# Third `pt` staging buffer for the Q/K split parts, paid for by a single-buffered `r` and gate scratch overlaid on it

A Trainium2 kernel in raw Bass, reviewed for correctness before it was run.

## The reference

~~~python
import numpy as np
import jax
import jax.numpy as jnp
def _softmax(x, axis=-1):
    return jax.nn.softmax(x, axis=axis)
def _gelu(x):
    return jax.nn.gelu(x, approximate=True)
def _silu(x):
    return jax.nn.silu(x)
def _sigmoid(x):
    return jax.nn.sigmoid(x)
def _layernorm(x, axis=-1, eps=1e-05):
    m = jnp.mean(x, axis=axis, keepdims=True)
    v = jnp.var(x, axis=axis, keepdims=True)
    return (x - m) / jnp.sqrt(v + eps)
def _scatter_add(tgt, idx, src, axis=0):
    return tgt.at[idx].add(src)
def _segment_sum(src, seg, n):
    return jax.ops.segment_sum(src, seg, n)
kernel_name = 'mk_adaln_d1_jaxref_r4_254cea'
def setup_inputs(seed: int=0):
    np.random.seed(seed)
    _w = jnp.asarray
    def _L0_attn_setup():
        import jax, jax.numpy as jnp
        import numpy as np
        D = 256
        H = 16
        HD = D // H
        B = 2
        T = 512
        def _apply_rotary(x, rope):
            x1, x2 = (x[..., ::2], x[..., 1::2])
            sin, cos = (rope[..., ::2], rope[..., 1::2])
            return jnp.concatenate([x1 * cos - x2 * sin, x1 * sin + x2 * cos], axis=-1)
        key = jax.random.key(seed)
        k0, k1, k2 = jax.random.split(key, 3)
        s = 1.0 / np.sqrt(D)
        return {'x': jax.random.normal(k0, (B, T, D), dtype=jnp.float32), 'qkv_w': jax.random.normal(k1, (D, 3 * D), dtype=jnp.float32) * s, 'qkv_b': jnp.zeros((3 * D,), dtype=jnp.float32), 'out_w': jax.random.normal(k2, (D, D), dtype=jnp.float32) * s, 'out_b': jnp.zeros((D,), dtype=jnp.float32)}
    _L0_attn_in = _L0_attn_setup()
    def _L0_ffn_setup():
        import jax, jax.numpy as jnp
        import numpy as np
        B, S, H = (1, 512, 256)
        E = 16
        I = 192
        TOPK = 4
        G = 4
        TOPK_G = 2
        SCALE = 2.5
        N_SHARED = 1
        def _route(x, gate_w, gate_bias):
            n = x.shape[0]
            logits = jnp.einsum('nh,eh->ne', x.astype(jnp.float32), gate_w)
            scores = jax.nn.sigmoid(logits)
            sb = scores + gate_bias
            gs = sb.reshape(n, G, E // G)
            group_scores = jnp.sum(jax.lax.top_k(gs, 2)[0], axis=-1)
            _, gidx = jax.lax.top_k(group_scores, TOPK_G)
            gmask = jnp.sum(jax.nn.one_hot(gidx, G, dtype=sb.dtype), axis=1)
            emask = jnp.repeat(gmask, E // G, axis=-1)
            masked = jnp.where(emask > 0, sb, -jnp.inf)
            _, tidx = jax.lax.top_k(masked, TOPK)
            w = jnp.take_along_axis(scores, tidx, axis=1)
            w = w / (jnp.sum(w, axis=-1, keepdims=True) + 1e-20)
            return (tidx, w * SCALE)
        key = jax.random.key(seed)
        ks = jax.random.split(key, 9)
        def rn(k, shape, scale=0.02):
            return jax.random.normal(k, shape, dtype=jnp.float32) * scale
        return dict(hidden_states=jax.random.normal(ks[0], (B, S, H), dtype=jnp.float32), gate_w=rn(ks[1], (E, H)), gate_bias=jax.random.normal(ks[2], (E,), dtype=jnp.float32) * 0.1, w1=rn(ks[3], (E, I, H)), w2=rn(ks[4], (E, H, I)), w3=rn(ks[5], (E, I, H)), ws1=rn(ks[6], (I * N_SHARED, H)), ws2=rn(ks[7], (H, I * N_SHARED)), ws3=rn(ks[8], (I * N_SHARED, H)))
    _L0_ffn_in = _L0_ffn_setup()
    _L0_c = _w((lambda *s: np.random.randn(*s).astype(np.float32) * 0.05)(4, 256))
    _L0_wmod = _w((lambda *s: np.random.randn(*s).astype(np.float32) * 0.05)(256, 6 * 256) * 256 ** (-0.5))
    _d = {'L0_attn_x': _L0_attn_in['x'], 'L0_attn_qkv_w': _L0_attn_in['qkv_w'], 'L0_attn_qkv_b': _L0_attn_in['qkv_b'], 'L0_attn_out_w': _L0_attn_in['out_w'], 'L0_attn_out_b': _L0_attn_in['out_b'], 'L0_ffn_gate_w': _L0_ffn_in['gate_w'], 'L0_ffn_gate_bias': _L0_ffn_in['gate_bias'], 'L0_ffn_w1': _L0_ffn_in['w1'], 'L0_ffn_w2': _L0_ffn_in['w2'], 'L0_ffn_w3': _L0_ffn_in['w3'], 'L0_ffn_ws1': _L0_ffn_in['ws1'], 'L0_ffn_ws2': _L0_ffn_in['ws2'], 'L0_ffn_ws3': _L0_ffn_in['ws3'], 'L0_c': _L0_c, 'L0_wmod': _L0_wmod}
    _x0 = _d['L0_attn_x']
    _d['L0_attn_x'] = jax.random.normal(jax.random.fold_in(jax.random.key(seed), 1), (4, 2048, 256), dtype=_x0.dtype)
    del _x0
    return _d
def reference(L0_attn_x, L0_attn_qkv_w, L0_attn_qkv_b, L0_attn_out_w, L0_attn_out_b, L0_ffn_gate_w, L0_ffn_gate_bias, L0_ffn_w1, L0_ffn_w2, L0_ffn_w3, L0_ffn_ws1, L0_ffn_ws2, L0_ffn_ws3, L0_c, L0_wmod):
    def _L0_attn_ref(x, qkv_w, qkv_b, out_w, out_b):
        import jax, jax.numpy as jnp
        import numpy as np
        D = 256
        H = 16
        HD = D // H
        B = 2
        T = 512
        def _apply_rotary(x, rope):
            x1, x2 = (x[..., ::2], x[..., 1::2])
            sin, cos = (rope[..., ::2], rope[..., 1::2])
            return jnp.concatenate([x1 * cos - x2 * sin, x1 * sin + x2 * cos], axis=-1)
        Bx, Tx, Dm = x.shape
        qkv = (x @ qkv_w + qkv_b).reshape(Bx, Tx, 3, H, HD).transpose(2, 0, 3, 1, 4)
        q, k, v = (qkv[0], qkv[1], qkv[2])
        inv_freq = 1.0 / 10000.0 ** (jnp.arange(0, HD, 2, dtype=jnp.float32) / HD)
        t = jnp.arange(Tx, dtype=jnp.float32)
        freqs = t[:, None] * inv_freq[None, :]
        rope = jnp.concatenate([jnp.sin(freqs), jnp.cos(freqs)], axis=-1)
        q = _apply_rotary(q, rope)
        k = _apply_rotary(k, rope)
        scale = HD ** (-0.5)
        scores = jnp.einsum('bhqd,bhkd->bhqk', q, k) * scale
        causal_mask = jnp.triu(jnp.ones((Tx, Tx), dtype=bool), 1)
        scores = jnp.where(causal_mask, -jnp.inf, scores)
        attn = jax.nn.softmax(scores, axis=-1)
        out = jnp.einsum('bhqk,bhkd->bhqd', attn, v)
        out = out.transpose(0, 2, 1, 3).reshape(Bx, Tx, Dm)
        return out @ out_w + out_b
    def _L0_ffn_ref(hidden_states, gate_w, gate_bias, w1, w2, w3, ws1, ws2, ws3):
        import jax, jax.numpy as jnp
        import numpy as np
        B, S, H = (1, 512, 256)
        E = 16
        I = 192
        TOPK = 4
        G = 4
        TOPK_G = 2
        SCALE = 2.5
        N_SHARED = 1
        def _route(x, gate_w, gate_bias):
            n = x.shape[0]
            logits = jnp.einsum('nh,eh->ne', x.astype(jnp.float32), gate_w)
            scores = jax.nn.sigmoid(logits)
            sb = scores + gate_bias
            gs = sb.reshape(n, G, E // G)
            group_scores = jnp.sum(jax.lax.top_k(gs, 2)[0], axis=-1)
            _, gidx = jax.lax.top_k(group_scores, TOPK_G)
            gmask = jnp.sum(jax.nn.one_hot(gidx, G, dtype=sb.dtype), axis=1)
            emask = jnp.repeat(gmask, E // G, axis=-1)
            masked = jnp.where(emask > 0, sb, -jnp.inf)
            _, tidx = jax.lax.top_k(masked, TOPK)
            w = jnp.take_along_axis(scores, tidx, axis=1)
            w = w / (jnp.sum(w, axis=-1, keepdims=True) + 1e-20)
            return (tidx, w * SCALE)
        b, s, h = hidden_states.shape
        x = hidden_states.reshape(-1, h)
        tidx, tw = _route(x, gate_w, gate_bias)
        n = x.shape[0]
        combine = jnp.zeros((n, E), x.dtype).at[jnp.arange(n)[:, None], tidx].add(tw)
        g = jnp.einsum('nh,eih->nei', x, w1)
        u = jnp.einsum('nh,eih->nei', x, w3)
        hact = jax.nn.silu(g) * u * combine[:, :, None]
        y = jnp.einsum('nei,ehi->nh', hact, w2)
        shared = jnp.einsum('ni,hi->nh', jax.nn.silu(x @ ws1.T) * (x @ ws3.T), ws2)
        return (y + shared).reshape(b, s, h)
    x = L0_attn_x
    mod = (_silu(L0_c) @ L0_wmod).reshape(L0_c.shape[0], 6, 1, -1)
    sa, ca, ga, sb, cb, gb = (mod[:, 0], mod[:, 1], mod[:, 2], mod[:, 3], mod[:, 4], mod[:, 5])
    ga = (2 * (ga >= 0) - 1) * jnp.maximum(jnp.abs(ga), 0.25)
    gb = (2 * (gb >= 0) - 1) * jnp.maximum(jnp.abs(gb), 0.25)
    h = _layernorm(x, axis=-1) * (1 + ca) + sa
    x = x + ga * _L0_attn_ref(h, L0_attn_qkv_w, L0_attn_qkv_b, L0_attn_out_w, L0_attn_out_b)
    h = _layernorm(x, axis=-1) * (1 + cb) + sb
    x = x + gb * _L0_ffn_ref(h, L0_ffn_gate_w, L0_ffn_gate_bias, L0_ffn_w1, L0_ffn_w2, L0_ffn_w3, L0_ffn_ws1, L0_ffn_ws2, L0_ffn_ws3)
    return x
_drawn_inputs = setup_inputs
def setup_inputs(seed=0):
    import zlib
    import numpy as np
    out = dict(_drawn_inputs(seed))
    spreads = {'L0_attn_qkv_b': (0.0, 0.306), 'L0_attn_out_b': (0.0, 0.34)}
    factors = {'L0_ffn_gate_w': 8.0,
     'L0_ffn_gate_bias': 8.0,
     'L0_ffn_w1': 8.0,
     'L0_ffn_w2': 8.0,
     'L0_ffn_w3': 8.0,
     'L0_ffn_ws1': 8.0,
     'L0_ffn_ws2': 8.0,
     'L0_ffn_ws3': 8.0}
    for name, (base, spread) in spreads.items():
        noise = np.random.default_rng([zlib.crc32(name.encode()), seed]).standard_normal(out[name].shape)
        drawn = base * np.exp(spread * noise) if base else spread * noise
        out[name] = jnp.asarray(drawn.astype(out[name].dtype))
    for name, factor in factors.items():
        out[name] = (out[name] * factor).astype(out[name].dtype)
    return out
~~~

## The kernel before

This version passed the check below.

Parts that the change does not touch are left out, as marked.

~~~python
from contextlib import ExitStack
import numpy as np
import concourse.bass as bass
from concourse import mybir
F32 = mybir.dt.float32
I32 = mybir.dt.int32
U32 = mybir.dt.uint32
BF16 = mybir.dt.bfloat16
ALU = mybir.AluOpType
ACT = mybir.ActivationFunctionType
AX = mybir.AxisListType
B, T, D, H, HD = 4, 2048, 256, 16, 16
N = B * T
NT = N // 128
E, I, G = 16, 192, 4
IH = I - 128
NE = E + 1
TOPK = 4
PARTS = 2
FIRST = (0, 32)
TILES = (32, 32)
MT = max(TILES)
NI = tuple(n * TOPK + E - 1 for n in TILES)
BIG = 1e30
EPS = 1e-5
XT, PT_, NP, XI, YG, RB, XQ, YO, OS = 3, 2, 9, 5, 3, 8, 6, 3, 3
OWN = 5
STEPS = [(c, kt) for c in range(4) for kt in range(4 * c + 4)]
W_PARTS = ((0, 3), (3, 6), (6, 9), (9, 12), (12, 15), (15, NE))
ROUTE_SLOTS = 167
LOADS = [(z, 64 * odd + row, odd, k, n) for odd in (0, 1)
         for z, row, k, n in ((0, 0, 0, 2), (0, 32, 0, 2), (1, 0, 0, 1), (1, 16, 0, 1), (1, 32, 1, 1), (1, 48, 1, 1))]
LOADS += [(z, 64 - 64 * odd + row, odd, k, 1) for odd in (0, 1) for z, row, k in ((0, 0, 2), (0, 16, 0), (1, 0, 0), (1, 16, 2))]
NL = len(LOADS)
class Arena:
    def __init__(self, nc, at, end=None):
        self.nc, self.at, self.end = nc, at, end
    def __call__(self, name, shape, dt):
        size = (int(np.prod(shape[1:])) * (2 if dt == BF16 else 4) + 31) // 32 * 32
        assert self.end is None or self.at + size <= self.end, name
        t = self.nc.alloc_sbuf_tensor_at(name, shape, dt, offset=self.at)
        self.at += size
        return t
class Sems(dict):
    def __init__(self, nc, ctx):
        self.nc, self.ctx = nc, ctx
    def __missing__(self, name):
        self[name] = self.ctx.enter_context(self.nc.semaphore(name))
        return self[name]
class Once:
    def __init__(self, eng):
        self.eng, self.seen = eng, {}
    def wait_ge(self, sem, value):
        if self.seen.get(sem.num, 0) < value:
            self.eng.wait_ge(sem, value)
            self.seen[sem.num] = value
class Order:
    def __init__(self):
        self.items, self.nth = [], {}
    def __call__(self, name, *at):
        seen = self.nth.setdefault(name, {})
        seen[at] = len(seen) + 1
# ... lines 63 to 376 left out
def program(nc, x, wqk, wv, bqk, bv, wo, ob, gw, gbias, w13, w2, cT, wmod, ropec, ropes, consts, fconst, out):
    def scratch(name, shape, dt=F32):
        return nc.dram_tensor(name, shape, dt, kind="Internal").ap()
# ... lines 380 to 388 left out
    with ExitStack() as ctx:
        s = Sems(nc, ctx)
        PB = ctx.enter_context(nc.psum_tensor("PB", [128, 8, 512], F32))
        A = Arena(nc, (int(nc.sbuf_base) + 31) // 32 * 32)
# ... lines 393 to 403 left out
        L = A("L", [128, NT, 16], F32)
# ... lines 405 to 410 left out
        FC = MT + NI[0] + 1 + 1 + 2 * E
        fc_s = A("fc_s", [128, FC], F32)
        osb = A("osb", [128, OS, 512], F32)
        d16 = A("d16", [128, 2, 16], F32)
        r16 = A("r16", [128, 2, 16], F32)
        rden = A("rden", [128, 2, 512], F32)
        xin = A("xin", [128, XI, 256], F32)
        xo = A("xo", [128, 2, 256], F32)
        h2t = A("h2t", [128, 3, 256], F32)
        lT = A("lT", [128, 2, 128], F32)
        gaB = A("gaB", [128, 256], F32)
        modB = A("modB", [128, 2, 256], F32)
        st6f = A("st6f", [128, 2, 6], F32)
        mvf = A("mvf", [128, 2, 2], F32)
        vef = A("vef", [128, 2], F32)
        rsf = A("rsf", [128, 2], F32)
        Rsg, Rsb, Rrk, Rcm, Rsa = (A(f"R{n}", [128, MT, 16], F32) for n in ("sg", "sb", "rk", "cm", "sa"))
        Rselb = A("Rselb", [128, MT, 16], BF16)
        Rwsum = A("Rwsum", [128, MT], F32)
        cnt, ntile, zidx, zpad = (A(f"R{n}", [128, 16], F32) for n in ("cnt", "ntile", "zidx", "zpad"))
        cend = A("cend", [128, 2, 16], F32)
        zidu = A("zidu", [128, PARTS, 16], U32)
        utri = A("utri", [128, 128], BF16)
        onesb = A("onesb", [128, 128], BF16)
        qo_at = A.at
        QO = A("QO", [128, 3, 4, T], BF16)
        ko_at = A.at
        KO = A("KO", [128, 3, 4, T], BF16)
        v_at = A.at
        V = A("V", [128, 2, 16, 68], F32)
        P = A("P", [128, NP, 2, 512], F32)
        ON = A("ON", [128, 2, T], F32)
        assert A.at <= int(nc.sbuf_usable_end)
        set2 = 2 * 4 * T * 2
        pools = [Arena(nc, nh_end, qo_at), Arena(nc, v_at + 16 * 68 * 4, int(nc.sbuf_usable_end))]
        one = 4 * T * 2
        late_pools = [Arena(nc, qo_at + one, qo_at + set2), Arena(nc, ko_at + one, ko_at + set2)]
        def A_(name, shape, dt, pools=pools):
            size = (int(np.prod(shape[1:])) * (2 if dt == BF16 else 4) + 31) // 32 * 32
            pool = next(p for p in [*pools, *late_pools] if p.at + size <= p.end)
            return pool(name, shape, dt)
        pt = [A_(f"pt{w}", [128, 3, 4, 512], BF16, late_pools) for w in range(PT_)]
        ta = A_("ta", [128, 2, 512], F32, late_pools)
        tb = A_("tb", [128, 2, 512], F32, late_pools)
        r = A_("r", [128, 2, 4, 512], F32)
        pe_at = next(p.at for p in pools if p.at + 16384 <= p.end)
        pe_ = A_("pe_", [128, 2, 4, 512], F32)
        wm_s = nc.alloc_sbuf_tensor_at("wm_s", [128, 2, 1536], F32, offset=pe_at)
        graw = nc.alloc_sbuf_tensor_at("graw", [4, 4, 256], F32, offset=pe_at + 12288)
        vst = A_("vst", [128, 2, 4, 4, 68], F32)
        xt = A_("xt", [128, XT, 4, 256], F32)
        xn = A_("xn", [128, 2, 4, 256], F32)
        hT = A_("hT", [128, 2, 2, 512], F32)
        rC = A_("rC", [128, T], F32)
        rS = A_("rS", [128, T], F32)
        cT_s = A_("cT_s", [128, 2, 4], F32)
        ce = A_("ce", [128, 2, 4], F32)
        cd = A_("cd", [128, 2, 4], F32)
        cr = A_("cr", [128, 2, 4], F32)
        sc = A_("sc", [128, 2, 4], F32)
        cons = A_("cons", [128, 2, 128], F32)
        gneg = A_("gneg", [4, 2, 256], F32)
        gsg = A_("gsg", [4, 2, 256], F32)
        wqk_s = A_("wqk_s", [128, 2, 512], F32)
        wv_s = A_("wv_s", [128, 2, 256], F32)
        bqk_s = A_("bqk_s", [128, 4], F32)
        bv_s = A_("bv_s", [128, 2], F32)
        bvB = A_("bvB", [128, 2, 128], F32)
        st6 = A_("st6", [128, 2, 4, 6], F32)
        mv = A_("mv", [128, 2, 4, 2], F32)
        ve = A_("ve", [128, 2, 4], F32)
        rstd = A_("rstd", [128, 2, 4], F32)
        assert ko_at - qo_at == 32 * 2 * I * 4 and NE <= 32
        W13 = nc.alloc_sbuf_tensor_at("W13", [128, 2, 32, 2 * I], F32, offset=qo_at)
        w_end = NE * 2 * I * 4
        xq3 = nc.alloc_sbuf_tensor_at("xq", [128, 3, 256], F32, offset=ko_at + w_end)
        xT = nc.alloc_sbuf_tensor_at("xT", [128, 2, 2, 128], F32, offset=ko_at + w_end + 3 * 256 * 4)
        assert w_end + 5 * 256 * 4 <= set2
        A.at = qo_at + w_end
        W2 = [A("W20", [128, NE, 256], F32)]
        GB = A("GB", [128, 4, 256], F32)
        assert A.at <= ko_at
        A.at = ko_at + w_end + 5 * 256 * 4
        W2.append(A("W21", [128, NE, 256], F32))
        assert A.at <= v_at
        A.at = v_at
        sl = A("sl", [128, 2, 256], F32)
        haT = A("haT", [128, 2, 2, 128], F32)
        yo2 = A("yo", [128, 2, 256], F32)
        ws = A("ws", [128, 2, 2, 2 * I], F32)
        yg = A("yg", [128, YG, 4, 256], F32)
        xq6 = A("xq6", [128, XQ - 3, 256], F32)
        W2S = [x[:, :, :].rearrange("p a (b c) -> p (a b) c", c=256) for x in (osb, rden)]
        yo = [yo2[:, 0], yo2[:, 1], mx[:, :, :, :].rearrange("p j t k -> p (j t k)")]
        xq = [*(xq3[:, k] for k in range(3)), *(xq6[:, k] for k in range(XQ - 3))]
        acc = A("acc", [128, MT, 256], F32)
        assert A.at <= int(nc.sbuf_usable_end)
        flat = {n: t[:, :, :].rearrange("p t e -> p (t e)") for n, t in (("sg", Rsg), ("rk", Rrk), ("sa", Rsa))}
        hs = [flat["sg"][:, 0:256], flat["sg"][:, 256:512], flat["rk"][:, 0:256]]
# ... lines 510 to 635 left out
        def _(sync):
# ... lines 637 to 639 left out
            def load_x(c):
                sync.dma_start(xt[:, c % XT], xch[c]).then_inc(s[f"l_x{c % XT}"], 16)
            def load_xi(b, t):
                i = 16 * b + t
                sync.dma_start(xin[:, i % XI], x[128 * i:128 * i + 128, :]).then_inc(s[f"l_xi{i % XI}"], 16)
            for name, *at in o.items:
                if name == "x":
                    (c,) = at
                    if c >= XT:
                        q.wait_ge(s["xn"], c - XT + 1)
                    load_x(c)
                    if c == 0:
# ... lines 652 to 662 left out
                elif name == "gates":
                    q.wait_ge(s["gate"], 8)
                    sync.dma_start(mod_d.rearrange("n b d -> b n d"), graw[:, :, :]).then_inc(s["w_mod"], 16)
                elif name == "vstore":
# ... lines 667 to 670 left out
                elif name == "lo":
# ... lines 672 to 674 left out
                    for z in (0, 1):
                        for k in range(3):
                            for half in (0, 1):
                                sync.dma_start(parts_d[b, :, z, k, 8 * half:8 * half + 8, tok:tok + 512],
                                               pt[w][:, k, 2 * z + half, :]).then_inc(s[f"w_p{w}"], 16)
                elif name == "loadg":
                    g, part = at
                    b, h0, k3 = g // 4, 4 * (g % 4), (g + 2) % 3
                    if g == 0:
                        for c in (1, 2, 3):
                            q.wait_ge(s[f"w_p{c % PT_}"], w_done[c])
                    elif g > 2:
                        q.wait_ge(s["pv"], pv_last[g - 3])
# ... lines 688 to 719 left out
                elif name == "oc":
# ... lines 721 to 723 left out
                    if n >= 2:
                        q.wait_ge(s["rd"], n - 1)
                    sync.dma_start(d16[:, k, :], osb[16:113:32, n % OS, :].rearrange("p (a f) -> p a f", f=16)).then_inc(s[f"l_d{k}"], 16)
                elif name == "inv":
                    b, gi, c = at
# ... lines 729 to 737 left out
                elif name == "pack":
# ... lines 739 to 743 left out
                    for j in range(4):
                        row = 64 * (gi % 2) + 16 * j
                        sync.dma_start(ON[row:row + 16, gi // 2, 512 * c:512 * c + 512],
                                       osb[32 * j:32 * j + 16, n % OS, :]).then_inc(s[f"w_on{n % OS}"], 16)
                elif name == "o_load":
                    b, t = at
# ... lines 750 to 756 left out
                    if i >= XI:
                        q.wait_ge(s["xn2"], i - XI + 1)
                        q.wait_ge(*t_x1(i - XI))
                    load_xi(b, t)
                elif name == "o_x1":
                    b, t = at
                    i = 16 * b + t
                    q.wait_ge(s["x1"], i + 1)
                    sync.dma_start(x1_d[128 * i:128 * i + 128, :], xin[:, i % XI]).then_inc(s[f"w_x1{i % XI}"], 16)
                elif name == "o_h2":
                    b, t = at
# ... lines 768 to 788 left out
                elif name == "jload":
                    (n,) = at
                    kind, p, i = jobs[n]
                    q.wait_ge(s["pv"], pv_last[14 if n < 3 else 15])
                    if n >= XQ:
                        q.wait_ge(s["jt"], n - XQ + 1)
                    if kind == "s":
                        q.wait_ge(*t_h2(i))
                        sync.dma_start(xq[n % XQ], h2_d[128 * i:128 * i + 128, :]).then_inc(s[f"l_q{n % XQ}"], 16)
                    else:
                        for k in range(3):
                            q.wait_ge(s[f"w_s{p}{k}"], s_last[p, k])
                        sync.dma_start(xq[n % XQ], xg_d[p][128 * i:128 * i + 128, :]).then_inc(s[f"l_q{n % XQ}"], 16)
                elif name == "xload":
                    (i,) = at
                    if i >= XI:
                        q.wait_ge(s["res"], i - XI + 1)
                    else:
                        q.wait_ge(s["xn2"], NT)
                        for k in range(XI):
                            q.wait_ge(*t_x1(NT - 1 - k))
                    q.wait_ge(*t_x1(i))
                    sync.dma_start(xin[:, i % XI], x1_d[128 * i:128 * i + 128, :]).then_inc(s[f"l_x1{i % XI}"], 16)
                elif name == "jdown":
                    (n,) = at
                    kind, p, i = jobs[n]
                    if kind == "x":
                        q.wait_ge(s["yo"], o.n("jdown", n))
                        sync.dma_start(y_d[p][128 * i:128 * i + 128, :], yo[n % YO]).then_inc(y_last[n][0], 16)
                elif name == "fin":
                    (i,) = at
                    n = sum(NI) + i
                    q.wait_ge(s["yo"], n + 1)
                    sync.dma_start(out[128 * i:128 * i + 128, :], yo[n % YO]).then_inc(y_last[n][0], 16)
                elif name == "second":
                    q.wait_ge(s["pv"], pv_last[15])
# ... lines 825 to 828 left out
        def _(pe):
# ... lines 830 to 843 left out
            for name, *at in o.items:
# ... lines 845 to 884 left out
                elif name == "v":
                    c, i = at
                    if i % 2 == 0:
                        if 2 * c + i // 2:
                            q.wait_ge(s["vb"], 2 * c + i // 2)
                        else:
                            q.wait_ge(s["gate"], 8)
                    for f in (0, 1):
                        mm = pe.matmul(PB[:, 6, 256 * (i % 2):256 * (i % 2) + 256], hT[:, c % 2, f, 128 * i:128 * i + 128],
# ... lines 894 to 1013 left out
                elif name == "jin":
                    (n,) = at
                    k = n % 2
                    q.wait_ge(s[f"l_q{n % XQ}"], 16 * (n // XQ + 1))
                    if n >= 2:
                        q.wait_ge(s["xT"], n - 1)
# ... lines 1020 to 1040 left out
                elif name == "jdown":
# ... lines 1042 to 1047 left out
                    else:
                        for wait in done_before:
                            q.wait_ge(*wait)
                    q.wait_ge(s["p0"], 3 if kind == "x" else 3 + 2 * B)
                    for f in (0, 1):
                        w = W2[f][:, expert(n), :] if kind == "x" else W2S[f][:, i // 16, :]
# ... lines 1054 to 1056 left out
        def _(dve):
# ... lines 1058 to 1071 left out
            for lo, v, cols in ((0, 0, 0), (0, 1, 64), (64, 0, 0), (64, 1, 64)):
                half = slice(lo, lo + 64)
                dve.tensor_copy(pick[half, v, cols:cols + 64], cons[half, 0, lo:lo + 64]).then_inc(s["c_k"], 1)
                dve.tensor_copy(tri[half, v, cols:cols + 64], cons[half, 1, lo:lo + 64]).then_inc(s["c_k"], 1)
            dve.tensor_copy(tri[0:64, 0, 64:128], cons[0:64, 1, 64:128]).then_inc(s["c_k"], 1)
            step = [0]
# ... lines 1078 to 1245 left out
            for name, *at in o.items:
                item = (name, *at)
                if name == "norm":
                    (c,) = at
                    z = c % 2
                    q.wait_ge(s[f"l_x{c % XT}"], 16 * (c // XT + 1))
                    for i in range(4):
                        dve.bn_stats(st6[:, z, i, :], xt[:, c % XT, i, :]).then_inc(s["ln"], 1)
                    q.wait_ge(s["ln"], 9 * c + 4)
                    for i in range(4):
# ... lines 1256 to 1273 left out
                elif name == "gates":
                    gate, two = graw[:, 0:2, :], PB[0:4, 6, :].rearrange("p (n d) -> p n d", d=256)
                    q.wait_ge(s["m_gate"], 1)
                    dve.tensor_copy(gate, PB[0:4, 1, :].rearrange("p (n d) -> p n d", d=256)).then_inc(s["gate"], 1)
                    dve.tensor_copy(graw[:, 2, :], two[:, 0, :]).then_inc(s["gate"], 1)
                    dve.tensor_scalar(graw[:, 3, :], two[:, 1, :], 1.0, None, ALU.add).then_inc(s["gate"], 1)
                    q.wait_ge(s["gate"], 1)
                    dve.tensor_scalar(gneg[:, :, :], gate, -1.0, None, ALU.mult).then_inc(s["gate"], 1)
                    dve.tensor_scalar(gsg[:, :, :], gate, 0.0, 2.0, ALU.is_ge, ALU.mult).then_inc(s["gate"], 1)
                    q.wait_ge(s["gate"], 5)
                    dve.tensor_tensor(gneg[:, :, :], gate, gneg[:, :, :], ALU.max).then_inc(s["gate"], 1)
                    q.wait_ge(s["gate"], 6)
                    dve.tensor_scalar(gneg[:, :, :], gneg[:, :, :], 0.25, None, ALU.max).then_inc(s["gate"], 1)
                    q.wait_ge(s["gate"], 7)
                    dve.scalar_tensor_tensor(out=gate, in0=gsg[:, :, :], scalar=-1.0, in1=gneg[:, :, :], op0=ALU.add,
                                             op1=ALU.mult).then_inc(s["gate"], 1)
                    q.wait_ge(s["m_bv"], 1)
                    q.wait_ge(s["l_o"], 48)
                    dve.tensor_tensor(obB[:, :], obB[:, :], PB[:, 7, 256:512], ALU.add).then_inc(s["obB"], 1)
                elif name == "rot":
                    c, z, half = at
                    tok = (c % 4) * 512
                    C, S = rC[:, tok:tok + 512], rS[:, tok:tok + 512]
# ... lines 1297 to 1308 left out
                elif name == "lo" and (at[0] < OWN or at[0] > 13):
                    (c,) = at
                    w = c % PT_
                    q.wait_ge(s["p_mid"], c + 1)
                    dve.tensor_tensor(pt[w][:, 2], pe_[:, c % 2], pt[w][:, 1], ALU.subtract).then_inc(s["lo_v"], 1)
                elif name == "max":
                    g, j, t, kc = at
# ... lines 1316 to 1324 left out
                elif name == "nturn":
# ... lines 1326 to 1331 left out
                    q.wait_ge(s["nh"], n)
                    dve.tensor_tensor(nh[:, p, 1, :], PB[0:32, bank, 0:128], nh[:, p, 0, :], ALU.subtract).then_inc(s["nl"], 1)
                elif name == "attend":
                    q.wait_ge(s["mx"], max_n(0, 3))
# ... lines 1336 to 1359 left out
                elif name == "o_stat":
# ... lines 1361 to 1363 left out
                    q.wait_ge(s["x1"], i + 1)
                    dve.bn_stats(st6f[:, k], xin[:, i % XI]).then_inc(s["ln2"], 1)
                    q.wait_ge(s["ln2"], 3 * i + 1)
                    if i >= 2:
# ... lines 1368 to 1416 left out
                elif name == "res":
                    p, t = at
                    i = FIRST[p] + t
                    q.wait_ge(s["gm"], o.n("gated", p, t))
                    q.wait_ge(s[f"l_x1{i % XI}"], xs_done[i])
                    dve.tensor_tensor(acc[:, t, :], acc[:, t, :], xin[:, i % XI], ALU.add).then_inc(s["res"], 1)
                elif name == "jgate":
                    (n,) = at
# ... lines 1425 to 1430 left out
                elif name == "jdown" and at[0] >= NI[0]:
                    (n,) = at
                    k, bank, (kind, p, i) = n % YO, 4 + n % 2, jobs[n]
                    q.wait_ge(s["dn"], n + 1)
                    q.wait_ge(*y_last[n - YO])
                    q.wait_ge(s["yo"], NI[0])
                    if kind == "x":
                        dve.tensor_copy(yo[k], PB[:, bank, 0:256]).then_inc(s["yo"], 1)
                    else:
                        q.wait_ge(s["res"], o.n("res", p, i - FIRST[p]))
                        dve.tensor_tensor(yo[k], PB[:, bank, 0:256], acc[:, i - FIRST[p], :], ALU.add).then_inc(s["yo"], 1)
        @block.scalar
        def _(act):
            q = Once(act)
            act_regs = [act.alloc_register(f"weights{j}") for j in range(2 * RB)]
            of = {}
            q.wait_ge(s["l_mod"], 32)
            act.activation(ce[:, :, :], cT_s[:, :, :], ACT.Exp, scale=-1.0).then_inc(s["c_exp"], 1)
            for name, *at in o.items:
                item = (name, *at)
                if name == "turn":
                    c, f = at
                    b, z = c // 4, c % 2
                    q.wait_ge(s["tp"], 2 * c + f + 1)
                    q.wait_ge(s["c_m"], 2)
                    if c >= 2:
                        q.wait_ge(s["v"], 2 * c - 2)
                    act.activation(hT[:, z, f, :], PB[:, 0, :], ACT.Identity, bias=mT[:, f, b:b + 1],
                                   scale=mT[:, 2 + f, b:b + 1]).then_inc(s["hT"], 1)
                elif name == "vb":
                    c, z = at
                    q.wait_ge(s["v"], 2 * c + z + 1)
                    q.wait_ge(s["c_p"], 1)
                    if c >= 2:
                        q.wait_ge(s[f"w_v{c % 2}"], 16 * (c // 2))
                    for i in (2 * z, 2 * z + 1):
                        ins = act.activation(vst[:, c % 2, :, i, :].rearrange("p g (h d) -> p g h d", d=17)[:, :, :, 0:16],
                                             PB[:, 6, 256 * (i % 2):256 * (i % 2) + 256].rearrange("p (g h d) -> p g h d", g=4, d=16),
                                             ACT.Copy)
                    ins.then_inc(s["vb"], 1)
                elif name == "hi":
                    (c,) = at
                    w = c % PT_
                    q.wait_ge(s["rsum"], 4 * c + 4)
                    if c >= PT_:
                        q.wait_ge(s[f"w_p{w}"], w_done[c - PT_])
                    act.activation(pt[w][:, 0], r[:, c % 2], ACT.Copy).then_inc(s["p_hi"], 1)
                elif name == "lo":
                    (c,) = at
                    q.wait_ge(s["p_rest"], c + 1)
                    act.activation(pt[c % PT_][:, 1], pe_[:, c % 2], ACT.Copy).then_inc(s["p_mid"], 1)
                elif name == "attend":
                    q.wait_ge(s["rsum"], 64)
                    q.wait_ge(s["rot"], 64)
                    q.wait_ge(s["xn"], 16)
                    q.wait_ge(s["qk"], 64)
                    q.wait_ge(s["lo_v"], n_lo["v"])
                    q.wait_ge(s["lo_g"], n_lo["g"])
                    q.wait_ge(s["w_mod"], 16)
                elif name == "exp":
                    g, i, p = at
                    n, c0 = nb(i)
                    q.wait_ge(s["st"], 2 * o.n(*item))
                    before = pbuf_before(g, i, p)
                    if before is not None:
                        q.wait_ge(s["pv"], o.n("pv", *before))
                    act.activation(P[:, pbuf(g, i, p), :, 0:n], PB[:, 2 * p:2 * p + 2, 0:n], ACT.Exp, scale=0.25).then_inc(s["exp"], 1)
                elif name == "oc":
                    b, gi, c = at
                    n = 4 * (4 * b + gi) + c
                    q.wait_ge(s["pv"], o.n("pv", 4 * b + gi, STEPS.index((c, 4 * c + 3))))
                    if n >= OS:
                        q.wait_ge(*packed[n - OS])
                    act.activation(osb[:, n % OS], PB[:, 7, :], ACT.Copy).then_inc(s["oc"], 1)
                elif name == "o_turn":
                    b, t = at
                    i = 16 * b + t
                    q.wait_ge(s["o_turn"], i + 1)
                    if i:
                        q.wait_ge(s["logits"], i)
                    act.activation(lT[:, :, :], PB[:, u.bank[item], 0:256].rearrange("p (f q) -> p f q", f=2),
                                   ACT.Copy).then_inc(s["lT"], 1)
                elif name == "sge":
                    (p,) = at
                    q.wait_ge(s["L"], FIRST[p] + TILES[p])
                    if p:
                        q.wait_ge(s["w_t0"], 16)
                        q.wait_ge(s["w_z0"], 16 * E)
                        for k in range(3):
                            q.wait_ge(s[f"w_s0{k}"], s_last[0, k])
                    act.activation(Rsg[:, 0:TILES[p], :], L[:, FIRST[p]:FIRST[p] + TILES[p], :], ACT.Exp, scale=-1.0).then_inc(s["sge"], 1)
                elif name == "w2":
                    q.wait_ge(s["exp"], 1280)
                    for lo, hi in ((0, 6), (6, 12), (12, NE)):
                        for f in (0, 1):
                            act.dma_start(W2[f][0:(128, IH)[f], lo:hi], w2[128 * f:128 * f + (128, IH)[f], lo:hi]).then_inc(s["l_ew2"], 16)
                elif name == "first":
                    p, t = at
# ... lines 1529 to 1533 left out
                    else:
                        q.wait_ge(s["proj"], 64)
                    act.activation(acc[:, t, :], yg[:, k, 0, :], ACT.Identity, scale=wts[:, i, 0:1]).then_inc(s["c0"], 1)
                elif name == "jdown" and at[0] < NI[0]:
                    (n,) = at
                    k = n % YO
                    q.wait_ge(s["dn"], n + 1)
                    if n >= YO:
                        q.wait_ge(*y_last[n - YO])
                    else:
                        q.wait_ge(s["nm"], 32)
                    act.activation(yo[k], PB[:, 4 + n % 2, 0:256], ACT.Copy).then_inc(s["yo"], 1)
                elif name == "jw":
                    (n,) = at
# ... lines 1548 to 1554 left out
                    if (p, i) not in of:
                        m, half = min(RB, NI[p] + 1 - i), i // RB % 2 * RB
                        act.load(act_regs[half:half + m], tile_e[p][:, i:i + m])
                        for j in range(m):
                            of[p, i + j] = act.snap(act_regs[half + j], min_val=0, max_val=E)
                    act.activation(ws[:, k], W13[:, :, bass.ds(of[p, i], 1), :].rearrange("p f o c -> p f (o c)"), ACT.Copy).then_inc(s["ws"], 1)
                elif name == "jin":
                    (n,) = at
                    k = n % 2
                    q.wait_ge(s["jt"], n + 1)
                    if n >= 2:
                        q.wait_ge(s["gu"], n - 1)
                    act.activation(xT[:, k], PB[:, k, 0:256].rearrange("p (f q) -> p f q", f=2), ACT.Copy).then_inc(s["xT"], 1)
                elif name == "jgate":
                    (n,) = at
                    k = n % 2
                    q.wait_ge(s["gu"], n + 1)
                    if n >= 2:
                        q.wait_ge(s["ha"], n - 1)
                    else:
                        q.wait_ge(s["pv"], pv_last[15])
                    act.activation(sl[:, k], PB[:, 2 + k, 0:256], ACT.Silu).then_inc(s["sl"], 1)
        @block.gpsimd
        def _(pool):
            q = Once(pool)
            pool.memset(vst[:, :, :, :, :], 1.0).then_inc(s["c_p"], 1)
            q.wait_ge(s["c_p"], 1)
            pool.memset(KO[96:98, 2, 0:4:2, :], 1.0).then_inc(s["c_p"], 1)
            pool.memset(KO[32:34, 2, 1:4:2, :], 1.0).then_inc(s["c_p"], 1)
            q.wait_ge(s["c_p"], 3)
            for name, *at in o.items:
                item = (name, *at)
                if name == "norm":
                    (c,) = at
                    z = c % 2
                    q.wait_ge(s["ln"], 9 * c + 9)
                    q.wait_ge(s["c_k"], 5)
                    pool.tensor_tensor(rstd[:, z, :], ve[:, z, :], mhalf[:, :], ALU.pow).then_inc(s["rs"], 1)
                elif name == "gates":
                    q.wait_ge(s["l_o"], 48)
                    pool.tensor_copy(bvB[:, :, :], bv_s[:, :].unsqueeze(2).broadcast_to([128, 2, 128])).then_inc(s["bvB"], 1)
                elif name == "rot":
                    c, z, half = at
                    q.wait_ge(s["rot"], 4 * c + 2 * z + half + 1)
                    if c >= 2:
                        q.wait_ge(s["p_rest"], c - 1)
                    pool.tensor_tensor(r[:, c % 2, 2 * z + half, :], ta[:, half], tb[:, half],
                                       (ALU.subtract, ALU.add)[half]).then_inc(s["rsum"], 1)
                elif name == "hi":
                    (c,) = at
                    q.wait_ge(s["p_hi"], c + 1)
                    q.wait_ge(s["rsum"], 4 * c + 4)
                    q.wait_ge(s["m_gate"], 1)
                    q.wait_ge(s["w_mod"], 16)
                    if c >= 2:
                        q.wait_ge(*lo_done[c - 2])
                    pool.tensor_tensor(pe_[:, c % 2], r[:, c % 2], pt[c % PT_][:, 0], ALU.subtract).then_inc(s["p_rest"], 1)
                elif name == "lo" and not (at[0] < OWN or at[0] > 13):
                    (c,) = at
                    w = c % PT_
                    q.wait_ge(s["p_mid"], c + 1)
                    pool.tensor_tensor(pt[w][:, 2], pe_[:, c % 2], pt[w][:, 1], ALU.subtract).then_inc(s["lo_g"], 1)
                elif name == "nturn":
                    g, p = at
                    k3 = (g + 2) % 3
                    q.wait_ge(s["nl"], o.n(*item))
                    q.wait_ge(s[f"l_g{k3}"], 16 * NL * (g // 3 + 1))
                    for j in (0, 1):
                        for k in (0, 1):
                            row = (96, 32)[j] + k
                            pool.dma_start(QO[row:row + 1, k3, 2 * p + j, :].rearrange("o (t q) -> o t q", q=128),
                                           nh[16 * j:16 * j + 16, p, k, :]).then_inc(s[f"w_nm{p}"], 16)
                elif name == "attend":
                    q.wait_ge(s["rot"], 64)
                    q.wait_ge(s["hT"], 32)
                    q.wait_ge(s["vb"], 32)
                    q.wait_ge(s["p_mid"], 16)
                    q.wait_ge(s["lo_v"], n_lo["v"])
                    q.wait_ge(s["lo_g"], n_lo["g"])
                    q.wait_ge(s["rsum"], 64)
                    q.wait_ge(s["w_mod"], 16)
                elif name == "route0" and at[0] == 0:
                    pool.memset(onesb[:, :], 1.0).then_inc(s["utri"], 1)
                    q.wait_ge(s["utri"], 1)
                    pool.affine_select(out=utri[:, :], in_=onesb[:, :], compare_op=ALU.is_gt, fill=0.0, base=0, pattern=[[1, 128]],
                                       channel_multiplier=-1).then_inc(s["utri"], 1)
                elif name == "exp" and diag(at[1]):
                    g, i, p = at
                    k = pbuf(g, i, p)
                    q.wait_ge(s["exp"], o.n(*item))
                    pool.affine_select(out=P[:, k, :, 0:128], in_=P[:, k, :, 0:128], compare_op=ALU.is_ge, fill=0.0, base=0,
                                       pattern=[[0, 2], [1, 128]], channel_multiplier=-1).then_inc(s["cut"], 1)
                elif name == "on":
# ... lines 1648 to 1650 left out
                    q.wait_ge(s[f"l_rd{n % 2}"], 64 * (n // 2 + 1))
                    pool.tensor_tensor(osb[:, n % OS], osb[:, n % OS], rden[:, n % 2], ALU.mult).then_inc(s["on"], 1)
                elif name == "o_x1":
                    b, t = at
                    i = 16 * b + t
                    q.wait_ge(s["xo"], i + 1)
                    q.wait_ge(s["l_mods"], 32 * (b + 1))
                    pool.tensor_tensor(xo[:, i % 2], xo[:, i % 2], gaB[:, :], ALU.mult).then_inc(s["xg"], 1)
                    q.wait_ge(s["xg"], i + 1)
                    q.wait_ge(s[f"l_xi{i % XI}"], rows_done["l_xi", i])
                    pool.tensor_tensor(xin[:, i % XI], xo[:, i % 2], xin[:, i % XI], ALU.add).then_inc(s["x1"], 1)
                elif name == "o_stat":
                    b, t = at
# ... lines 1664 to 1666 left out
                    if i >= 2:
                        q.wait_ge(s["xn2"], i - 1)
                    pool.tensor_tensor(rsf[:, k:k + 1], vef[:, k:k + 1], mhalf[:, 0:1], ALU.pow).then_inc(s["rs2"], 1)
                elif name == "o_h2":
                    b, t = at
                    i = 16 * b + t
                    q.wait_ge(s["xn2"], i + 1)
                    q.wait_ge(s["l_mods"], 32 * (b + 1))
                    pool.tensor_tensor(h2t[:, i % 3], h2t[:, i % 3], modB[:, 1], ALU.mult).then_inc(s["md2"], 1)
                    q.wait_ge(s["md2"], i + 1)
                    pool.tensor_tensor(h2t[:, i % 3], h2t[:, i % 3], modB[:, 0], ALU.add).then_inc(s["h2"], 1)
                elif name == "zero":
                    (p,) = at
                    q.wait_ge(s["routed"], p + 1)
                    pool.memset(zr, 0.0).then_inc(s["zr"], 1)
                elif name == "zpad":
                    p, z = at
# ... lines 1684 to 1694 left out
                elif name == "yg":
# ... lines 1696 to 1700 left out
                    if t >= YG:
                        q.wait_ge(s["cb"], o.n("comb", p, t - YG, TOPK - 1))
                    elif p:
                        q.wait_ge(s["cb"], o.n("comb", p - 1, TILES[p - 1] - 1, TOPK - 1))
# ... lines 1705 to 1707 left out
def tables():
# ... lines 1709 to 1723 left out
    return np.ascontiguousarray(np.tile(c, (16, 1))), np.ascontiguousarray(np.tile(s, (16, 1))), cons, fcon
def kernel(L0_attn_x, L0_attn_qkv_w, L0_attn_qkv_b, L0_attn_out_w, L0_attn_out_b, L0_ffn_gate_w, L0_ffn_gate_bias,
# ... lines 1726 to 1759 left out
    args = {n: nc.dram_tensor(f"in_{n}", v.shape, mybir.dt.from_np(v.dtype), kind="ExternalInput").ap()
            for n, v in arrays.items()}
    args["out"] = nc.dram_tensor("out_0", (N, D), F32, kind="ExternalOutput").ap()
# ... lines 1763 to 1766 left out
~~~

## The change

The three-way bf16 split of the rotated Q and K gets a third staging buffer, so that the scalar engine waits for the stores of chunk c-3 instead of chunk c-2 before it writes a new high part. The 12288 bytes per partition come from making `r` single-buffered and from laying `gneg` and `gsg` over it, since the gates are finished before rotation needs `r`. Pool's rotation now waits for the previous chunk's remainder, and for the gate arithmetic on chunk 0.

~~~diff
--- before.py
+++ after.py
@@ -22,9 +22,9 @@
 MT = max(TILES)
 NI = tuple(n * TOPK + E - 1 for n in TILES)
 BIG = 1e30
 EPS = 1e-5
-XT, PT_, NP, XI, YG, RB, XQ, YO, OS = 3, 2, 9, 5, 3, 8, 6, 3, 3
+XT, PT_, NP, XI, YG, RB, XQ, YO, OS = 3, 3, 9, 5, 3, 8, 6, 3, 3
 OWN = 5
 STEPS = [(c, kt) for c in range(4) for kt in range(4 * c + 4)]
 W_PARTS = ((0, 3), (3, 6), (6, 9), (9, 12), (12, 15), (15, NE))
 ROUTE_SLOTS = 167
@@ -448,16 +448,19 @@
         def A_(name, shape, dt, pools=pools):
             size = (int(np.prod(shape[1:])) * (2 if dt == BF16 else 4) + 31) // 32 * 32
             pool = next(p for p in [*pools, *late_pools] if p.at + size <= p.end)
             return pool(name, shape, dt)
-        pt = [A_(f"pt{w}", [128, 3, 4, 512], BF16, late_pools) for w in range(PT_)]
+        pt = [A_(f"pt{w}", [128, 3, 4, 512], BF16, late_pools if w < 2 else pools) for w in range(PT_)]
         ta = A_("ta", [128, 2, 512], F32, late_pools)
         tb = A_("tb", [128, 2, 512], F32, late_pools)
-        r = A_("r", [128, 2, 4, 512], F32)
+        r_at = next(p.at for p in pools if p.at + 8192 <= p.end)
+        r = A_("r", [128, 4, 512], F32)
         pe_at = next(p.at for p in pools if p.at + 16384 <= p.end)
         pe_ = A_("pe_", [128, 2, 4, 512], F32)
         wm_s = nc.alloc_sbuf_tensor_at("wm_s", [128, 2, 1536], F32, offset=pe_at)
         graw = nc.alloc_sbuf_tensor_at("graw", [4, 4, 256], F32, offset=pe_at + 12288)
+        gneg = nc.alloc_sbuf_tensor_at("gneg", [4, 2, 256], F32, offset=r_at)
+        gsg = nc.alloc_sbuf_tensor_at("gsg", [4, 2, 256], F32, offset=r_at + 2048)
         vst = A_("vst", [128, 2, 4, 4, 68], F32)
         xt = A_("xt", [128, XT, 4, 256], F32)
         xn = A_("xn", [128, 2, 4, 256], F32)
         hT = A_("hT", [128, 2, 2, 512], F32)
@@ -468,10 +471,8 @@
         cd = A_("cd", [128, 2, 4], F32)
         cr = A_("cr", [128, 2, 4], F32)
         sc = A_("sc", [128, 2, 4], F32)
         cons = A_("cons", [128, 2, 128], F32)
-        gneg = A_("gneg", [4, 2, 256], F32)
-        gsg = A_("gsg", [4, 2, 256], F32)
         wqk_s = A_("wqk_s", [128, 2, 512], F32)
         wv_s = A_("wv_s", [128, 2, 256], F32)
         bqk_s = A_("bqk_s", [128, 4], F32)
         bv_s = A_("bv_s", [128, 2], F32)
@@ -1473,9 +1474,9 @@
                     w = c % PT_
                     q.wait_ge(s["rsum"], 4 * c + 4)
                     if c >= PT_:
                         q.wait_ge(s[f"w_p{w}"], w_done[c - PT_])
-                    act.activation(pt[w][:, 0], r[:, c % 2], ACT.Copy).then_inc(s["p_hi"], 1)
+                    act.activation(pt[w][:, 0], r[:, :, :], ACT.Copy).then_inc(s["p_hi"], 1)
                 elif name == "lo":
                     (c,) = at
                     q.wait_ge(s["p_rest"], c + 1)
                     act.activation(pt[c % PT_][:, 1], pe_[:, c % 2], ACT.Copy).then_inc(s["p_mid"], 1)
@@ -1595,11 +1596,13 @@
                     pool.tensor_copy(bvB[:, :, :], bv_s[:, :].unsqueeze(2).broadcast_to([128, 2, 128])).then_inc(s["bvB"], 1)
                 elif name == "rot":
                     c, z, half = at
                     q.wait_ge(s["rot"], 4 * c + 2 * z + half + 1)
-                    if c >= 2:
-                        q.wait_ge(s["p_rest"], c - 1)
-                    pool.tensor_tensor(r[:, c % 2, 2 * z + half, :], ta[:, half], tb[:, half],
+                    if c:
+                        q.wait_ge(s["p_rest"], c)
+                    else:
+                        q.wait_ge(s["gate"], 8)
+                    pool.tensor_tensor(r[:, 2 * z + half, :], ta[:, half], tb[:, half],
                                        (ALU.subtract, ALU.add)[half]).then_inc(s["rsum"], 1)
                 elif name == "hi":
                     (c,) = at
                     q.wait_ge(s["p_hi"], c + 1)
@@ -1607,9 +1610,9 @@
                     q.wait_ge(s["m_gate"], 1)
                     q.wait_ge(s["w_mod"], 16)
                     if c >= 2:
                         q.wait_ge(*lo_done[c - 2])
-                    pool.tensor_tensor(pe_[:, c % 2], r[:, c % 2], pt[c % PT_][:, 0], ALU.subtract).then_inc(s["p_rest"], 1)
+                    pool.tensor_tensor(pe_[:, c % 2], r[:, :, :], pt[c % PT_][:, 0], ALU.subtract).then_inc(s["p_rest"], 1)
                 elif name == "lo" and not (at[0] < OWN or at[0] > 13):
                     (c,) = at
                     w = c % PT_
                     q.wait_ge(s["p_mid"], c + 1)
~~~

## The check

The check is the build for the chip, then a run in the instruction-level simulator with its race detector on. The run must end, and the outputs must be finite and agree with the reference within bounds. The ways it can end:

A. it passes
B. a data race: two accesses to the same memory (SBUF, PSUM or DRAM) that nothing orders, a PSUM bank conflict among them
C. a semaphore race: a wait that different increments can meet, or an increment or clear that is not ordered with a wait and can change what the wait sees
D. deadlock or hang: instructions wait on each other for ever, whether the build finds the cycle, the simulator stops, or the run times out
E. NaN or inf turns up in an output or on the way
F. wrong values: finite, but they differ from the reference by more than the check allows
G. a read of memory that was never written or still holds another tile's data, or an access out of bounds
H. the build refuses the kernel: no space, an operand or instruction that the hardware rules do not allow, or a check of the builder such as low-precision accumulation
I. the chip stops the program with an error

## The review, before the run

**Space.** `pt2` adds 12288 bytes per partition. `r` gives back 8192, and `gneg` plus `gsg` give back 4096, so the total is unchanged. `pt0`, `pt1`, `ta` and `tb` still fill the two 16384-byte late pools exactly. First fit now puts `pt2`, `r` and `pe_` (36864 bytes) at the front of pool 0. A packing failure is possible but needs an unlucky base. `r_at` uses the same first-fit rule as `r`, so the overlay lands correctly.

**`r`, single buffer.** Pool writes r(c) after `q.wait_ge(s["p_rest"], c)`, which is its own subtraction of chunk c-1. That subtraction waited for `p_hi`, so the scalar engine's read is finished too. This is safe provided item `hi` c-1 precedes `rot` c in the hidden order; otherwise Pool waits on itself.

**`gneg`/`gsg` over `r`.** The vector engine's last read carries the eighth `gate` increment, and `rot` 0 waits for `gate` 8. This is safe if `gates` comes early in the order. PE's `v` item already waits for the same value.

**Reuse of `pt` during projection.** `hi` waits for `w_done[c - PT_]` on `w_p{c % 3}`. Each chunk stores 12 DMAs of 16 on its slot's semaphore. For group 0, `for c in (1, 2, 3)` covers slots 1, 2 and 0. This is safe. The hidden waits before group 2 overwrites the late pools must now cover chunks 13 and 15.

**`pt2` at the end of projection: least trusted.** `pt0` and `pt1` lie in set 1 of QO and KO, which a later `loadg` overwrites. `pt2` lies in `pools`, starting at `nh_end`, and that space belongs to attention-phase tensors.

From `fc_s` on, the layout is 864 bytes and then `osb` with 6144. If `nh_end` falls just before `fc_s`, `osb` covers offsets 864 to 7008 of the pool. If L and some routing tensors come first, it moves up by perhaps 4 to 7 KiB. In both cases it intersects `pt2` at 0 to 12288.

The last user of `pt2` is chunk 14, and its 12 stores read the buffer asynchronously. The first writer of `osb` is the scalar engine's `oc` item: `act.activation(osb[:, n % OS], PB[:, 7, :], ACT.Copy)`. For n = 0 it waits only for `pv`.

The scalar `attend` list waits for `rsum`, `rot`, `xn`, `qk`, `lo_v`, `lo_g` and `w_mod`. `lo_v` and `lo_g` prove that `pt2` was written, not that its stores have read it. The engine's last `w_p2` wait is `w_done[11]`, made at `hi` 14.

PV for group 0 needs group 0's Q, K and V, hence early chunks only, so no `w_p2` completion for chunk 14 reaches `oc` through PE. Pool's `attend` has no `w_p` wait either. In the old layout these bytes were `r`, read only by engines, and `lo_v`/`lo_g` covered those reads.

**`vst` may move too.** The remainder of pool 0 shrinks. If L and its neighbours add less than 7296 bytes to pool 0, the 8704-byte `vst` goes to pool 1, over V[1] and the first slots of P. `exp` writes P[0] without waiting for `w_v`, while the last `vstore` may still be reading. This is the same kind of hazard.

**Numerics and layout.** `r[:, :, :]` has the same [128, 4, 512] shape as `pe_[:, c % 2]` and `pt[w][:, 0]`. The arithmetic is unchanged, there are no new uninitialised reads, and PSUM is untouched.

The most likely outcome is an unordered DMA read of `pt2` against the first `osb` write. A hidden wait in another engine's `attend` that reaches `oc` would close it, but no shown line does.

A 16%, B 64%, C 1%, D 9%, E 1%, F 2%, G 1%, H 5%, I 1%

Forecast: B

## The result

The version failed with a data race.

~~~text
RaceCondition: Single-core race (core 0)
WRITE(P_98) without proper synchronization with prior op READ(vst_111) that updates w_v1 to 128, but this WRITE only waited on w_v1 >= 112. The prior op is SDMA packets on HWDGE queue of SP (qSPDynamicHW) engines 0,1,2,3,4,5,6,7,8,9,10,11,12,13,14,15 (#252 on engine 0).
Prior Instruction I-449 :  SP DMACopy wait:S[vb]>=32 out=[dt.float32@v_rows_set+1671984:[[1088, 128], [139264, 4], [1, 272]]] in=[dt.float32@vst_111_set+1088:[[2176, 128], [272, 4], [1, 272]]] queue=qSPDynamicHW mode=Copy oob_is_err=True cce_op=AluOpType.bypass single_packet=False ant_dge_precooked=True  update:S[w_v1]+=16
Current Instruction I-43243 : ACT Activation wait:S[st]>=2 out=[dt.float32@P_98_set:[[9216, 128], [1, 1024]]] in=[dt.float32@PB_set:[[4096, 128], [1, 1024]], 0, 0.25, 0] func=ActivationFunctionType.Exp  update:S[exp]++1
~~~

## The repair

A later version passed the same check. Against the failing version:

~~~diff
--- before.py
+++ after.py
@@ -1475,18 +1475,20 @@
                     q.wait_ge(s["rsum"], 4 * c + 4)
                     if c >= PT_:
                         q.wait_ge(s[f"w_p{w}"], w_done[c - PT_])
                     act.activation(pt[w][:, 0], r[:, :, :], ACT.Copy).then_inc(s["p_hi"], 1)
                 elif name == "lo":
                     (c,) = at
                     q.wait_ge(s["p_rest"], c + 1)
                     act.activation(pt[c % PT_][:, 1], pe_[:, c % 2], ACT.Copy).then_inc(s["p_mid"], 1)
                 elif name == "attend":
+                    for k in (0, 1):
+                        q.wait_ge(s[f"w_v{k}"], 8 * 16)
                     q.wait_ge(s["rsum"], 64)
                     q.wait_ge(s["rot"], 64)
                     q.wait_ge(s["xn"], 16)
                     q.wait_ge(s["qk"], 64)
                     q.wait_ge(s["lo_v"], n_lo["v"])
                     q.wait_ge(s["lo_g"], n_lo["g"])
                     q.wait_ge(s["w_mod"], 16)
                 elif name == "exp":
                     g, i, p = at
@@ -1496,18 +1498,21 @@
                     if before is not None:
                         q.wait_ge(s["pv"], o.n("pv", *before))
                     act.activation(P[:, pbuf(g, i, p), :, 0:n], PB[:, 2 * p:2 * p + 2, 0:n], ACT.Exp, scale=0.25).then_inc(s["exp"], 1)
                 elif name == "oc":
                     b, gi, c = at
                     n = 4 * (4 * b + gi) + c
                     q.wait_ge(s["pv"], o.n("pv", 4 * b + gi, STEPS.index((c, 4 * c + 3))))
                     if n >= OS:
                         q.wait_ge(*packed[n - OS])
+                    else:
+                        for w in range(PT_):
+                            q.wait_ge(s[f"w_p{w}"], n_w[w])
                     act.activation(osb[:, n % OS], PB[:, 7, :], ACT.Copy).then_inc(s["oc"], 1)
                 elif name == "o_turn":
                     b, t = at
                     i = 16 * b + t
                     q.wait_ge(s["o_turn"], i + 1)
                     if i:
                         q.wait_ge(s["logits"], i)
                     act.activation(lT[:, :, :], PB[:, u.bank[item], 0:256].rearrange("p (f q) -> p f q", f=2),
                                    ACT.Copy).then_inc(s["lT"], 1)
~~~

## Which parts matter

Each of these was run through the same check:

- only the part of the repair at lines 1484 to 1484 (from `q.wait_ge(s["rsum"], 64)`) of the failing version: failed with a data race ("RaceCondition: Single-core race (core 0) / WRITE(osb_66) without proper synchronization with prior op READ(pt2_102) that updates w_p2 to 848, but this WRITE only waited on w_p2 >= 768. The prior op is SDMA packets on HWDGE queue of SP (qSPDynamicHW) engines 0,1,2,3,4,5,6,7,8,9,10,11,12,13,14,15 (#257 on engine 0). / Prior Instruction I-455 :  SP DMACopy out=[dt.bfloat16@qk_parts_set+9503744:[[196608, 16], [2048, 8], [1, 512]]] in=[dt.bfloat16@pt2_102_set+4096:[[6144, 128], [1, 1], [1, 512]]] queue=qSPDynamicHW mode=Copy oob_is_err=True cce_op=AluOpType.b")
- only the part of the repair at lines 1505 to 1505 (from `act.activation(osb[:, n % OS], PB[:, 7, :], ACT.Copy).then_inc(s["oc"]`) of the failing version: failed with a data race, as before

## Why

The change keeps the total size but alters the packing, and two staging buffers land under early attention tensors without a wait for the DMAs that still read them.

**Reported race.** Before the change, `r` and `pe_`, 32768 bytes, came ahead of `vst` in first-fit order. Now `pt2`, `r` and `pe_` do, 12288 + 8192 + 16384 = 36864 bytes. The extra 4096 is what `gneg` and `gsg` used to take after `vst`. With `pt2` and the other two in pool 0, the 8704-byte `vst` no longer fits there.

It goes to the front of pool 1, at `v_at + 16 * 68 * 4` = `v_at` + 4352. `V` is 8704 bytes, so `P` starts at `v_at` + 8704. The second half of `vst` starts at 4352 + 4352 = 8704, exactly under `P` slot 0. No other start fits the message: the tensors placed in the pools ahead of `vst` are at least 8192 bytes each, and behind any of them in pool 1 this half would miss slot 0.

The prior instruction waits for `vb` 32 and reads `vst` from element 1088. That is the store of chunk 15 from half 1, the eighth odd chunk, which brings `w_v1` to 8 × 16 = 128. The scalar engine's last wait on that semaphore is in its own `vb` item, `16 * (c // 2)` = 112 at c = 15. Its printed `attend` list has no `w_v`.

The current instruction waits for `st` 2, so it is the first `exp`, and it writes 1024 elements from the start of `P`. A slot's first use has no `pv` wait. Nothing ties this write to chunk 15's store. The preceding version passed, and the same overlap would have had the same waits, so `vst` was then evidently in pool 0.

**Second race.** With only the `attend` part applied, the checker reports `osb` written over `pt2`. `w_p2` reaches 768 after chunks 2, 5, 8 and 11 (4 × 12 × 16), which is the last value the scalar engine waited for, through `w_done[11]` at `hi` 14. The value 848 is the fifth store of chunk 14. Its source offset 4096 is part 2, block 0, as the loop order gives. The `oc` item waited only for `pv`.

**Repair.** `q.wait_ge(s[f"w_v{k}"], 8 * 16)` in `attend` makes `exp` wait for all eight stores of each half. The `else` branch in `oc` makes the first `osb` writes wait for the `pt` stores. Later `oc` items follow on the same engine. The `attend` part alone fails on `osb`. The `oc` part alone fails with a data race, given only as "as before". Both are therefore needed, and together they passed. They wait on the semaphores that the stores themselves raise, so they address the hazard and not only the report.

The single-buffered `r`, the `gneg`/`gsg` overlay and the `rot` waits were left alone and passed.

**Not settled.** The definition of `n_w` is not printed. Whether `w_v0` is needed is also open: half 0 lies over `V[1]`, not `P`, and the waits before that load are not shown. The waits for `w_p0` and `w_p1` were not tried separately.

## On a chip

It could do harm on a chip: the DMA page says that only the full completion increment shows a DMA to be done, so a late store could send `exp` results to DRAM as V rows of chunk 15, or `osb` data as Q/K parts of chunk 14, with no error. Nothing shown measures whether those stores would still be running that late; the early attention loads and matmuls probably give them time, which is chance and not order.

## The review in hindsight

The forecast of B was right, and both races that the runs show were named. The deciding step on `pt2` was: "The engine's last `w_p2` wait is `w_done[11]`, made at `hi` 14." The partial run reports exactly that, 768 waited for and 848 outstanding.

The race the checker met first was the one ranked second: "`exp` writes P[0] without waiting for `w_v`, while the last `vstore` may still be reading." Its condition, less than 7296 bytes ahead of `fc_s`, could not be settled from the printed code, since `nh_end` and several allocations are left out.

One weakness is that the review did not work out which of the two comes first. It called `pt2` against the first `osb` write the most likely outcome. On the scalar engine `exp` must come before `oc`, because `oc` waits for `pv`, which consumes `P`. So if `vst` moves at all, its race is the earlier one. The review also did not work out that half 1 of `vst` starts exactly at `P`, which would have singled out chunk 15 and `w_v1`.

## What to carry to other kernels

When a resize or reorder feeds a first-fit allocator, recompute where every later tensor lands, even if the total is unchanged: here `vst` moved although no line naming it changed. For each overlaid address, list every access to the old tenant that may still be in flight, DMA reads included, and the first writes of the new one on each engine, and check that a wait covers the full completion count of each such access. Semaphores that show a staging buffer was filled say nothing about the DMA that empties it. After one such race is closed, look for the next, since the checker stops at the first.
